# A change to a kernel

A Trainium2 kernel in raw Bass. Each change is traced through the code before it is run; then its result is given, and at the end why.

## The inputs

The reference program's inputs, by name, type and shape:

~~~text
x: float32 [16, 56, 128]
ctx_1024: float32 [16, 1500, 128]
fside_SxS2_0: float32 [56, 1500]
L0_attn_Wq: float32 [128, 128]
L0_attn_Wk: float32 [128, 128]
L0_attn_Wv: float32 [128, 128]
L0_attn_Wo: float32 [128, 128]
L0_xattn_W_q: float32 [128, 1024]
L0_xattn_W_k: float32 [128, 1024]
L0_xattn_W_v: float32 [128, 1024]
L0_xattn_W_out: float32 [1024, 128]
L0_xattn_b_out: float32 [128]
L0_ffn_gate_w: float32 [128, 8]
L0_ffn_w1: float32 [8, 128, 512]
L0_ffn_w2: float32 [8, 512, 128]
L1_attn_wq_c: float32 [128]
L1_attn_wq_b: float32 [128]
L1_attn_wk_c: float32 [128]
L1_attn_wk_b: float32 [128]
L1_attn_wv_c: float32 [128]
L1_attn_wv_b: float32 [128]
L1_attn_wo_c: float32 [128]
L1_attn_wo_b: float32 [128]
L1_xattn_W_q: float32 [128, 128]
L1_xattn_b_q: float32 [128]
L1_xattn_W_k: float32 [128, 128]
L1_xattn_b_k: float32 [128]
L1_xattn_W_v: float32 [128, 128]
L1_xattn_b_v: float32 [128]
L1_xattn_W_o: float32 [128, 128]
L1_xattn_b_o: float32 [128]
L1_ffn_Wg: float32 [128, 8]
L1_ffn_bg: float32 [8]
L1_ffn_Wt: float32 [128, 1]
L1_ffn_bt: float32 [1]
L1_ffn_W1: float32 [8, 128, 512]
L1_ffn_b1: float32 [8, 512]
L1_ffn_W2: float32 [8, 512, 128]
L1_ffn_b2: float32 [8, 128]
~~~

## The kernel

This version passes the check below. Parts that the changes do not touch are left out, as marked.

~~~python
import math
import numpy as np
import concourse.bass as bass
from concourse import mybir
from contextlib import ExitStack
B, S, D = 16, 56, 128
NTOK = B * S
HALF = NTOK // 2
HB = B // 2
NH = 16
HQ = NH * S
NT = HQ // 128
HD = D // NH
XD = 64
S2 = 1500
KC = 125
NC = S2 // KC
KB = 500
NKB = S2 // KB
E = 8
FF = 512
NF = FF // 128
CAP = 2 * S // E
EPS = 1e-5
THRESHOLD = 0.125
GA, GB = 4, 3
QCOLS = (128, 96)
WCOLS = E + 1
HL_COLS = 4 * S2 + 4 * HQ + 2 * NC * 128 + 6 * 512 + S2 + HQ
CONST_LOADS = 6
SA_LOADS, XA_LOADS, FFN_LOADS = 12, 9, 6 + B
def decoder_kernel(nc, t, out):
    fp32, fp32r = mybir.dt.float32, mybir.dt.float32r
    ALU, ACT, AX = mybir.AluOpType, mybir.ActivationFunctionType, mybir.AxisListType.X
    ctx = ExitStack()
    with ctx:
        def sb(name, shape, dt=fp32):
            return ctx.enter_context(nc.sbuf_tensor(name, shape, dt))
        def sem(name):
            return ctx.enter_context(nc.semaphore(name))
# ... lines 41 to 54 left out
        xa_bias = sb("xa_bias", [128, 5])
# ... lines 56 to 60 left out
        X = sb("X", [128, NTOK])
        sm_stat = sb("sm_stat", [128, 2, 4, NT])
        QO = sb("QO", [128, B, HQ])
        ctxT = sb("ctxT", [128, S2])
        ctxV = sb("ctxV", [128, NC, 128])
        prob = [sb("prob_a", [128, GA, S2]), sb("prob_b", [128, GB, S2])]
        part_max = sb("part_max", [128, 2, NKB])
        neg_max = sb("neg_max", [128, NT])
        row_sum = sb("row_sum", [128, NT])
        row_inv = sb("row_inv", [128, NT])
        inv_diag = [sb(f"inv_diag{i}", [128, 4, 128]) for i in range(2)]
        inv_cols = sb("inv_cols", [128, 512])
        HL = sb("HL", [128, HL_COLS], fp32r)
        hl_taken = [0]
        def halved(rows, cols):
            at = hl_taken[0]
            hl_taken[0] += cols
            assert hl_taken[0] <= HL_COLS, hl_taken
            return HL[0:rows, at:at + cols]
        kH, kL, qH, qL = ([halved(128, n) for i in range(2)] for n in (S2, S2, HQ, HQ))
# ... lines 81 to 83 left out
        bias_sel = halved(128, HQ)
        w1 = [ctxT[:, i * FF:(i + 1) * FF] for i in range(2)]
        w2 = [ctxV[:, i * NF:(i + 1) * NF, :] for i in range(2)]
        hidden = prob[0][:, :, 0:NTOK]
        QO_flat = QO[:, :, :].rearrange("p b q -> p (b q)")
        taken = [0]
        def carve(rows, cols):
            at = taken[0]
            taken[0] += cols
            assert taken[0] <= B * HQ
            return QO_flat[0:rows, at:at + cols]
# ... lines 95 to 98 left out
        pT = [carve(128, 512) for i in range(3)]
# ... lines 100 to 123 left out
        XC, SQ, XN = (prob1[:, i * NTOK:(i + 1) * NTOK] for i in range(3))
# ... lines 125 to 127 left out
        PS = ctx.enter_context(nc.psum_tensor("PS", [128, 8, 512], fp32))
        PSF = PS[:, :, :].rearrange("p a b -> p (a b)")
        def two(bank):
            return PS[:, bank:bank + 2, 0:HALF]
        def halves(x):
            return x.rearrange("p (a b) -> p a b", a=2)
# ... lines 134 to 141 left out
        pool_step = sem("pool_step")
# ... lines 143 to 145 left out
        fold_mm, fold_ev = sem("fold_mm"), sem("fold_ev")
        bias_split = sem("bias_split")
        names = ("q diag scores mx exp tr trc pv idiag inv invc norm out "
                 "qh trh tra keh kspl vspl kmm kev vmm vev vo qp qpa qpd").split()
        xa = [{n: sem(f"xa{l}_{n}") for n in names} for l in range(2)]
        ld_k = [sem(f"ld_k{l}") for l in range(2)]
        ld_v = sem("ld_v")
# ... lines 153 to 156 left out
            def __init__(self):
                self.count = 0
            def link(self, eng, ins):
                ins.then_inc(dve_step, 1)
                self.count = self.count + 1
                eng.wait_ge(dve_step, self.count)
# ... lines 163 to 178 left out
        def norm_scalar(act, n):
            act.wait_ge(ln_centred, n + 1)
            nc.scalar.activation(SQ[:, :], XC[:, :], ACT.Square).then_inc(ln_squared, 1)
            act.wait_ge(ln_var, n + 1)
            nc.scalar.activation(halves(SQ[:, :]), two(2), ACT.Sqrt, bias=eps[:, 0:1]).then_inc(ln_std, 1)
        def norm_vector(dve, n, chain):
            dve.wait_ge(ln_mean, n + 1)
            nc.vector.tensor_tensor(halves(XC[:, :]), halves(X[:, :]), two(0), ALU.subtract)\
                .then_inc(ln_centred, 1)
            dve.wait_ge(ln_std, n + 1)
            chain.link(dve, nc.vector.reciprocal(SQ[:, :], SQ[:, :]))
            nc.vector.tensor_tensor(XN[:, :], XC[:, :], SQ[:, :], ALU.mult).then_inc(xn_ready, 1)
        def wait_past(eng, signal, b, back):
            if not isinstance(b, int) or b >= back:
                eng.wait_ge(signal, b - (back - 1))
        def live(b):
            return not isinstance(b, int) or 0 <= b < B
        def rounds(eng, step):
            for i in range(4):
                step(i, i % 2)
            with eng.Fori(4, B - 3, 2) as i:
                step(i, 0)
                step(i + 1, 1)
            for i in range(B - 2, B + 2):
                step(i, i % 2)
# ... lines 204 to 218 left out
            def scores(b, p):
                wait_past(pe, m["sub"], b, 2)
                pe.wait_ge(m["diag"], b + 1)
                for j in range(NT):
                    mm = nc.tensor.matmul(PS[:, p, j * S:(j + 1) * S], q_diag[p][:, j * 128:(j + 1) * 128],
                                          k_all[:, bass.ds(b * S, S)], start=True, stop=True)
                mm.then_inc(m["scores"], 1)
            def turn(b, p):
                pe.wait_ge(m["norm"], b + 1)
                base = (2 + 2 * p) * 512
                for j in range(NT):
                    mm = nc.tensor.transpose(PSF[:, base + j * 128:base + (j + 1) * 128],
                                             sm_p[p][:, j * S:j * S + 128], ident[:, :])
                mm.then_inc(m["tr"], 1)
            def await_values(b):
                pe.wait_ge(m["vnow"], b + 1)
                pe.wait_ge(m["trc"], b + 1)
                wait_past(pe, m["att"], b, 2)
            def values(b, p):
                for j in range(4):
                    r = slice(32 * j, 32 * j + 32)
                    mm = nc.tensor.matmul(PS[r, 6 + p, 0:4 * S], v_now[p][:, r],
                                          sm_pT[p][:, j * 4 * S:(j + 1) * 4 * S], start=True, stop=True)
                mm.then_inc(m["pv"], 1)
            scores(0, 0)
            scores(1, 1)
            def step(i, p):
                if live(i + 2):
                    scores(i + 2, p)
                if live(i - 2):
                    await_values(i - 2)
                if live(i - 1):
                    turn(i - 1, 1 - p)
                if live(i - 2):
                    values(i - 2, p)
# ... lines 254 to 263 left out
            def diagonal(b, p):
                wait_past(pool, m["scores"], b, 2)
                q = q_all[:, bass.ds(b * S, S)].rearrange("p (a q) -> p a q", a=1)
                nc.gpsimd.tensor_tensor(
                    q_diag[p][:, :].rearrange("p (h q) -> p h q", h=NH), q.broadcast_to([128, NH, S]),
                    head_mask[:, :].rearrange("p (h a) -> p h a", a=1).broadcast_to([128, NH, S]),
                    ALU.mult).then_inc(m["diag"], 1)
# ... lines 271 to 285 left out
            def exps(b, p):
                act.wait_ge(m["sub"], b + 1)
                wait_past(act, m["norm"], b, 2)
                nc.scalar.activation(sm_d[p][:, :, :], sm_d[p][:, :, :], ACT.Exp).then_inc(m["exp"], 1)
            def copy_probs(b, p):
                act.wait_ge(m["tr"], b + 1)
                wait_past(act, m["pv"], b, 2)
                base = (2 + 2 * p) * 512
                nc.scalar.activation(sm_pT[p][:, 0:HQ], PSF[0:S, base:base + HQ], ACT.Copy).then_inc(m["trc"], 1)
            def take_values(b, p):
                wait_past(act, m["pv"], b, 2)
                nc.scalar.activation(v_now[p][:, :], v_flat[:, bass.ds(b * D, D)], ACT.Copy).then_inc(m["vnow"], 1)
            def copy_out(b, p):
                act.wait_ge(m["pv"], b + 1)
                nc.scalar.activation(att[:, bass.ds(b * 4 * S, 4 * S)], PS[:, 6 + p, 0:4 * S], ACT.Copy)\
                    .then_inc(m["att"], 1)
            act.wait_ge(m["qkv"], 3)
            exps(0, 0)
            def step(i, p):
                if live(i + 1):
                    exps(i + 1, 1 - p)
                if live(i - 2):
                    copy_out(i - 2, p)
                if live(i - 1):
                    take_values(i - 1, 1 - p)
                    copy_probs(i - 1, 1 - p)
            rounds(act, step)
        def self_vector(dve, l, chain):
# ... lines 314 to 343 left out
            def stat(p, k):
                return sm_stat[:, p, k, :]
            def spread(x):
                return x.rearrange("p (j a) -> p j a", a=1).broadcast_to([128, NT, S])
            def centre(b, p):
                dve.wait_ge(m["scores"], b + 1)
                sc = PS[:, p, 0:NT * S].rearrange("p (j k) -> p j k", j=NT)
                chain.link(dve, nc.vector.tensor_reduce(stat(p, 0), sc, AX, ALU.max))
                wait_past(dve, m["norm"], b, 2)
                nc.vector.tensor_tensor(sm_d[p][:, :, :], sc, spread(stat(p, 0)), ALU.subtract)\
                    .then_inc(m["sub"], 1)
            def normalise(b, p):
                dve.wait_ge(m["exp"], b + 1)
                chain.link(dve, nc.vector.tensor_reduce(stat(p, 1), sm_d[p][:, :, :], AX, ALU.add))
                chain.link(dve, nc.vector.reciprocal(stat(p, 2), stat(p, 1)))
                wait_past(dve, m["tr"], b, 2)
                nc.vector.tensor_tensor(sm_p[p][:, 0:NT * S].rearrange("p (j s) -> p j s", j=NT), sm_d[p][:, :, :], spread(stat(p, 2)), ALU.mult)\
                    .then_inc(m["norm"], 1)
            centre(0, 0)
            start = chain.count
            def step(i, p):
                if live(i):
                    chain.count = i * 3 + start
                if live(i + 1):
                    centre(i + 1, 1 - p)
                if live(i):
                    normalise(i, p)
            rounds(dve, step)
            dve.wait_ge(m["out"], 1)
            if l == 0:
                nc.vector.tensor_tensor(halves(X[:, :]), halves(X[:, :]), two(0), ALU.add).then_inc(x_ready, 1)
            else:
                nc.vector.scalar_tensor_tensor(halves(X[:, :]), two(0), sa_bias[:, 3:4], halves(X[:, :]),
                                               ALU.add, ALU.add).then_inc(x_ready, 1)
        def fold_tensor(pe):
            pe.wait_ge(ld_fold, 16 * 4)
            for k in range(8):
                odd, r = k // 2 % 2, slice(XD * (k // 2 % 2), XD * (k // 2 % 2) + XD)
                for j in range(4):
                    pair = 4 * (k % 2) + j
                    mm = nc.tensor.matmul(PS[:, k, j * 128:(j + 1) * 128], fold_in[r, 2 * (k // 4), pair, :],
                                          fold_in[r, 2 * (k // 4) + 1, pair, :], start=True, stop=True)
                mm.then_inc(fold_mm, 1)
        def fold_scalar(act):
            for k in range(8):
                act.wait_ge(fold_mm, k + 1)
                dst = (qk_fold, vo_fold)[k // 4][:, :, :].rearrange("p (g a) c -> p a g c", a=2)
                nc.scalar.activation(dst[:, k // 2 % 2, 4 * (k % 2):4 * (k % 2) + 4, :],
                                     PS[:, k, :].rearrange("p (h c) -> p h c", h=4), ACT.Copy,
                                     scale=XD ** -0.5 if k < 4 else 1.0).then_inc(fold_ev, 1)
        def bias_vector(dve, chain):
            f, s = prob0[:, 0:S2], prob0[:, S2:S2 + HQ]
            dve.wait_ge(ld_bias, 48)
            nc.vector.tensor_copy(bias_sel, s)
            chain.link(dve, nc.vector.tensor_copy(bias_rows, f))
            nc.vector.tensor_tensor(bias_rows[64:128, :], f[64:128, :], bias_rows[64:128, :].bitcast(fp32),
                                    ALU.subtract).then_inc(bias_split, 1)
        def cross_tensor(pe, l, n):
            m = xa[l]
            pe.wait_ge(xn_ready, n + 1)
            if l == 0:
                pe.wait_ge(fold_ev, 8)
                for h in range(NH):
                    p = h % 2
                    if h >= 2:
                        pe.wait_ge(m["qpa" if p == 0 else "qpd"], h // 2)
                    for a in range(2):
                        mm = nc.tensor.matmul(PS[:, 2 * p + a, 0:HALF], qk_fold[:, h, :],
                                              XN[:, a * HALF:(a + 1) * HALF], start=True, stop=True)
                    mm.then_inc(m["qp"], 1)
                pe.wait_ge(m["qpa"], NH // 2)
                pe.wait_ge(m["qpd"], NH // 2)
                pe.wait_ge(bias_split, 1)
            else:
                pe.wait_ge(ld_xa, 16 * XA_LOADS)
                for a in range(2):
                    mm = nc.tensor.matmul(PS[:, a, 0:HALF], xa_w[:, 0, :], XN[:, a * HALF:(a + 1) * HALF],
                                          start=True, stop=True)
                mm.then_inc(m["qp"], 1)
                pe.wait_ge(m["qpd"], 1)
            def project(b, par, piece):
                if piece == 0:
                    pe.wait_ge(ld_k[1], (b + 1) * 16)
                    wait_past(pe, m["invc"], 2 * b, 4)
                    if not isinstance(b, int) or b:
                        pe.wait_ge(m["vev"], 3 * b)
                if piece == 3:
                    wait_past(pe, m["invc"], 2 * b, 3)
                if piece < 3:
                    if piece:
                        pe.wait_ge(m["kev"], 3 * b + piece)
                    nc.tensor.matmul(PS[:, 7, 0:KB], xa_w[:, 1, :], ctxT[:, piece * KB:(piece + 1) * KB],
                                     start=True, stop=True).then_inc(m["kmm"], 1)
                else:
                    if piece == 3:
                        pe.wait_ge(m["kev"], 3 * b + 3)
                    else:
                        pe.wait_ge(m["vev"], 3 * b + piece - 3)
                    for j in range(4):
                        c = 4 * (piece - 3) + j
                        mm = nc.tensor.matmul(PS[0:KC, 7, j * 128:(j + 1) * 128],
                                              ctxT[:, c * KC:(c + 1) * KC], xa_w[:, 2, :],
                                              start=True, stop=True)
                    mm.then_inc(m["vmm"], 1)
            def scores(b, par, s):
                if s == 0:
                    pe.wait_ge(m["q"], b + 1)
                    if l == 0:
                        pe.wait_ge(m["kspl"], b + 1)
                    else:
                        pe.wait_ge(m["kev"], 3 * b + 3)
                wait_past(pe, m["exp"], NT * b + s, 1)
                rows = slice(s * 128, (s + 1) * 128)
                for j in range(NKB):
                    cols = slice(j * KB, (j + 1) * KB)
                    dst = PS[:, j, 0:KB]
                    nc.tensor.matmul(dst, qH[par][:, rows], kH[par][:, cols], start=True, stop=False)
                    nc.tensor.matmul(dst, qH[par][:, rows], kL[par][:, cols], start=False, stop=False)
                    mm = nc.tensor.matmul(dst, qL[par][:, rows], kH[par][:, cols], start=False, stop=l == 1)
                    if l == 0:
                        mm = nc.tensor.matmul(dst, bias_sel[:, rows], bias_rows[:, cols], start=False, stop=True)
                    mm.then_inc(m["scores"], 1)
            def transposes(b, g, k):
                at = 2 * NC * b + NC * g + k
                size = (GA, GB)[g]
                if k == 0:
                    pe.wait_ge(m["exp"], NT * b + (GA if g == 0 else NT))
                if l == 0:
                    wait_past(pe, m["trc"], at, 2)
                else:
                    wait_past(pe, m["tra" if k % 2 else "trc"], NC * b + NC // 2 * g + k // 2, 1)
                for j in range(size):
                    mm = nc.tensor.transpose(PS[0:KC, 3 + k % 2, j * 128:(j + 1) * 128],
                                             prob[g][:, j, k * KC:(k + 1) * KC], ident[:, :])
                mm.then_inc(m["tr"], 1)
            def product(b, par, g, k):
                at = 2 * NC * b + NC * g + k
# ... lines 481 to 483 left out
                if l == 0:
                    if g == 0 and k % 4 == 0:
                        pe.wait_ge(m["vspl"], 3 * b + k // 4 + 1)
                    pe.wait_ge(m["trc"], at + 1)
                    dst, n, p = PS[:, 5 + g, 0:128 * size], 128 * size, k % 3
                    v_hi, v_lo = vH[0:KC, k, :], vL[0:KC, k, :]
# ... lines 490 to 493 left out
                else:
                    if g == 0 and k == 0:
                        pe.wait_ge(m["vev"], 3 * b + 3)
                    pe.wait_ge(m["tra" if k % 2 else "trc"], NC * b + NC // 2 * g + k // 2 + 1)
                    n = QCOLS[g]
                    for j in range(4):
                        r = slice(32 * j, 32 * j + 32)
# ... lines 501 to 503 left out
            def sums(b, g):
                size = (GA, GB)[g]
                pe.wait_ge(m["idiag"], 2 * b + g + 1)
                wait_past(pe, m["invc"], 2 * b + g, 1)
                if l == 1 and not (isinstance(b, int) and b + (2 if g else 1) >= B):
                    pe.wait_ge(m["kev" if g else "vev"], 3 * b + (9 if g else 6))
                if l == 0:
                    mm = nc.tensor.matmul(PS[:, 7, 0:128 * size], ones[:, :],
# ... lines 512 to 522 left out
                mm.then_inc(m["inv"], 1)
            def chunk(b, par, g, k, first):
                transposes(b, g, k)
                if k >= 2:
                    product(b, par, g, k - 2)
                elif not first:
                    pb, pp, pg = (b, par, 0) if g else (b - 1, 1 - par, 1)
                    product(pb, pp, pg, NC - 2 + k)
                    if k == 1:
                        sums(pb, pg)
            def batch(b, par):
                first = isinstance(b, int) and b == 0
                last = isinstance(b, int) and b == B - 1
                for s in range(NT):
                    scores(b, par, s)
                    if s < GA and not first:
                        for k in range(3 * s, 3 * s + 3):
                            chunk(b - 1, 1 - par, 1, k, False)
                    if s >= GA:
                        for k in range(4 * (s - GA), 4 * (s - GA) + 4):
                            chunk(b, par, 0, k, first)
                    if l == 1 and not last and s != 3:
                        project(b + 1, 1 - par, s if s < 3 else s - 1)
# ... lines 546 to 573 left out
        def cross_gpsimd(pool, l):
# ... lines 575 to 584 left out
            else:
                pool.wait_ge(m["qpa"], NH // 2)
                pool.wait_ge(m["qpd"], NH // 2)
            steps = [0]
            def once(x):
                o = ones[0:x.shape[0], 0:1]
                if len(x.shape) == 3:
                    o = o.rearrange("p (a b) -> p a b", a=1)
                return o.broadcast_to(list(x.shape))
            def link(ins):
                ins.then_inc(pool_step, 1)
                pool_count[0] = pool_count[0] + 1
                steps[0] += 1
                pool.wait_ge(pool_step, pool_count[0])
            def halve(hi, lo, x, last):
                link(nc.gpsimd.tensor_tensor(hi, x, once(x), ALU.mult))
                nc.gpsimd.tensor_tensor(lo, x, hi.bitcast(fp32), ALU.subtract).then_inc(last, 1)
            def queries(b, par):
                wait_past(pool, m["scores"], 21 * b, 22)
                if l == 0:
                    nc.gpsimd.tensor_copy(qH[par], QO_flat[:, bass.ds(b * HQ, HQ)]).then_inc(m["qh"], 1)
                else:
                    q = q_all[:, bass.ds(b * S, S)].rearrange("p (a q) -> p a q", a=1)
                    link(nc.gpsimd.tensor_tensor(
                        q_diag1.rearrange("p (h q) -> p h q", h=NH), q.broadcast_to([128, NH, S]),
                        head_mask[:, :].rearrange("p (h a) -> p h a", a=1).broadcast_to([128, NH, S]),
                        ALU.mult))
                    by4 = q_diag1.rearrange("p (j c) -> p j c", j=4)
                    for g, (lo, n) in enumerate(((0, 128), (128, 96))):
                        dst = slice(0, 512) if g == 0 else slice(512, HQ)
                        link(nc.gpsimd.tensor_tensor(qH[par][:, dst].rearrange("p (j c) -> p j c", j=4),
                                                     by4[:, :, lo:lo + n], once(by4[:, :, lo:lo + n]), ALU.mult))
                        ins = nc.gpsimd.tensor_tensor(
                            qL[par][:, dst].rearrange("p (j c) -> p j c", j=4), by4[:, :, lo:lo + n],
                            qH[par][:, dst].bitcast(fp32).rearrange("p (j c) -> p j c", j=4), ALU.subtract)
                    ins.then_inc(m["q"], 1)
                    pool.wait_ge(m["q"], b + 1)
            def context_T(b, par):
                pool.wait_ge(ld_k[0], (b + 1) * 16)
                halve(kH[par], kL[par], ctxT[:, :], m["kspl"])
            def context(b):
                pool.wait_ge(ld_v, (b + 1) * 16)
                for i in range(3):
                    wait_past(pool, m["pv"], 2 * NC * b + 4 * i, 9)
                    c = slice(4 * i, 4 * i + 4)
                    halve(vH[0:KC, c, :], vL[0:KC, c, :], ctxV[0:KC, c, :], m["vspl"])
            def batch(b, par):
                if not (isinstance(b, int) and b == B - 1):
                    queries(b + 1, 1 - par)
                    if l == 0:
                        context_T(b + 1, 1 - par)
                if l == 0:
                    context(b)
            queries(0, 0)
            if l == 0:
                context_T(0, 0)
            batch(0, 0)
            batch(1, 1)
            batch(2, 0)
            steps[0] = 0
            start = pool_count[0]
            per_batch = 4 if l == 0 else 3
            with pool.Fori(3, B - 2, 2) as i:
                pool_count[0] = (i - 3) * per_batch + start
                batch(i, 1)
# ... lines 650 to 653 left out
        def cross_sync(sp, l):
            m = xa[l]
            def load(b):
                if l == 0:
                    wait_past(sp, m["kspl"], b, 1)
                else:
                    wait_past(sp, m["vmm"], 3 * b, 1)
                sp.dma_start(ctxT[:, :], t["ctx_T"][bass.ds(b, 1), :, :].rearrange("a p n -> (a p) n"))\
                    .then_inc(ld_k[l], 16)
                if l == 0:
                    wait_past(sp, m["vspl"], 3 * b, 1)
                    sp.dma_start(ctxV[0:KC, :, :],
                                 t["ctx_1024"][bass.ds(b, 1), :, :].rearrange("a (c p) d -> (a p) c d", p=KC))\
                        .then_inc(ld_v, 16)
# ... lines 668 to 672 left out
        def cross_scalar(act, l):
            m = xa[l]
            if l == 0:
                for h in range(0, NH, 2):
                    act.wait_ge(m["qp"], h + 1)
                    for a in range(2):
                        ins = nc.scalar.activation(
                            QO[:, a * HB:(a + 1) * HB, h * S:(h + 1) * S],
                            PS[:, a, 0:HALF].rearrange("p (b s) -> p b s", b=HB), ACT.Copy)
                    ins.then_inc(m["qpa"], 1)
            def keys(b, par, piece):
                act.wait_ge(m["kmm"], 3 * b + piece + 1)
                if piece == 0:
                    wait_past(act, m["scores"], 21 * b, 22)
                nc.scalar.activation(kH[par][:, piece * KB:(piece + 1) * KB], PS[:, 7, 0:KB], ACT.Identity,
                                     bias=xa_bias[:, 1:2]).then_inc(m["keh"], 1)
            def copy_chunk(b, g, k):
                if l == 1 and k % 2 == 0:
                    return
                at = 2 * NC * b + NC * g + k
                n = 128 * (GA, GB)[g]
                act.wait_ge(m["tr"], at + 1)
                wait_past(act, m["pv"], at, 3)
                if l == 0:
                    nc.scalar.activation(pH[k % 3][0:KC, 0:n], PS[0:KC, 3 + k % 2, 0:n], ACT.Copy)\
                        .then_inc(m["trh"], 1)
                else:
                    nc.scalar.activation(pT[k % 3][0:KC, 0:n], PS[0:KC, 4, 0:n], ACT.Copy).then_inc(m["tra"], 1)
            def exps(b, par, s):
                g = 0 if s < GA else 1
                act.wait_ge(m["mx"], NT * b + s + 1)
                if s == 0:
                    wait_past(act, m["tr"], 2 * NC * b, 1 + NC)
                if s == GA:
                    wait_past(act, m["tr"], 2 * NC * b, 1)
                if s == 0 or s == GA:
                    wait_past(act, m["idiag"], 2 * b + g, 2)
                nc.scalar.activation(prob[g][:, s - GA * g, :].rearrange("p (j k) -> p j k", j=NKB),
                                     PS[:, 0:NKB, 0:KB], ACT.Exp, bias=neg_max[:, s:s + 1],
                                     accum_out=row_sum[:, s:s + 1]).then_inc(m["exp"], 1)
            def copy_inv(b, g):
                n = 128 * (GA, GB)[g] if l == 0 else QCOLS[g]
                act.wait_ge(m["inv"], 2 * b + g + 1)
                wait_past(act, m["norm"], 2 * b + g, 1)
                nc.scalar.activation(inv_cols[:, 0:n], PS[:, 7, 0:n], ACT.Copy).then_inc(m["invc"], 1)
            def chunk(b, g, k, first):
                copy_chunk(b, g, k)
                if k == 1 and not first:
                    copy_inv(*((b, 0) if g else (b - 1, 1)))
            def batch(b, par):
                first = isinstance(b, int) and b == 0
                last = isinstance(b, int) and b == B - 1
                for s in range(NT):
                    if s < GA:
                        todo = [] if first else [(b - 1, 1, k, False) for k in range(3 * s, 3 * s + 3)]
                    else:
                        todo = [(b, 0, k, first) for k in range(4 * (s - GA), 4 * (s - GA) + 4)]
                    for c in todo[:1]:
                        chunk(*c)
                    exps(b, par, s)
                    for c in todo[1:]:
                        chunk(*c)
                    if l == 1 and not last and s < 3:
                        keys(b + 1, 1 - par, s)
            if l == 1:
                for piece in range(3):
                    keys(0, 0, piece)
            batch(0, 0)
            batch(1, 1)
            batch(2, 0)
# ... lines 743 to 749 left out
        def cross_vector(dve, l, chain):
            m = xa[l]
            if l == 0:
                for h in range(1, NH, 2):
                    dve.wait_ge(m["qp"], h + 1)
                    for a in range(2):
                        ins = nc.vector.tensor_copy(
                            QO[:, a * HB:(a + 1) * HB, h * S:(h + 1) * S],
                            PS[:, 2 + a, 0:HALF].rearrange("p (b s) -> p b s", b=HB))
                    ins.then_inc(m["qpd"], 1)
            else:
                dve.wait_ge(m["qp"], 1)
                nc.vector.tensor_scalar(halves(q_all[:, :]), two(0), xa_bias[:, 0:1], HD ** -0.5,
                                        ALU.add, ALU.mult).then_inc(m["qpd"], 1)
            def keys(b, par, piece):
                dve.wait_ge(m["keh"], 3 * b + piece + 1)
                c = slice(piece * KB, (piece + 1) * KB)
                nc.vector.scalar_tensor_tensor(kL[par][:, c], PS[:, 7, 0:KB], xa_bias[:, 1:2],
                                               kH[par][:, c].bitcast(fp32), ALU.add, ALU.subtract)\
                    .then_inc(m["kev"], 1)
            def values(b, par, piece):
                dve.wait_ge(m["vmm"], 3 * b + piece + 1)
                if piece == 0:
                    wait_past(dve, m["pv"], 2 * NC * b, 2 * NC + 1)
                nc.vector.tensor_tensor(
                    vals[par][0:KC, 4 * piece:4 * piece + 4, :],
                    PS[0:KC, 7, :].rearrange("p (c d) -> p c d", c=4),
                    xa_bv[0:KC, :].rearrange("p (a d) -> p a d", a=1).broadcast_to([KC, 4, D]),
                    ALU.add).then_inc(m["vev"], 1)
            def maxima(b, s):
                for j in range(NKB):
                    dve.wait_ge(m["scores"], 21 * b + NKB * s + j + 1)
                    ins = nc.vector.tensor_reduce(part_max[:, s % 2, j:j + 1], PS[:, j, 0:KB], AX, ALU.max)
                    if j < NKB - 1:
                        ins.then_inc(dve_step, 1)
                        chain.count = chain.count + 1
                chain.link(dve, ins)
                wait_past(dve, m["exp"], NT * b + s, NT)
                nc.vector.tensor_reduce(neg_max[:, s:s + 1], part_max[:, s % 2, :], AX, ALU.max, negate=True)\
                    .then_inc(m["mx"], 1)
            def copy_chunk(b, g, k):
                at = 2 * NC * b + NC * g + k
                n = 128 * (GA, GB)[g]
                if l == 0:
                    dve.wait_ge(m["trh"], at + 1)
                    wait_past(dve, m["pv"], at, 3)
                    nc.vector.tensor_tensor(pL[k % 3][0:KC, 0:n], PS[0:KC, 3 + k % 2, 0:n],
                                            pH[k % 3][0:KC, 0:n].bitcast(fp32), ALU.subtract)\
                        .then_inc(m["trc"], 1)
                elif k % 2 == 0:
                    dve.wait_ge(m["tr"], at + 1)
                    wait_past(dve, m["pv"], at, 3)
                    nc.vector.tensor_copy(pT[k % 3][0:KC, 0:n], PS[0:KC, 3, 0:n]).then_inc(m["trc"], 1)
            def reciprocals(b, g):
                lo, size = (0, GA) if g == 0 else (GA, GB)
                dve.wait_ge(m["exp"], NT * b + lo + size)
                chain.link(dve, nc.vector.reciprocal(row_inv[:, lo:lo + size], row_sum[:, lo:lo + size]))
                wait_past(dve, m["inv"], 2 * b + g, 2)
                nc.vector.tensor_tensor(
                    inv_diag[g][:, 0:size, :],
                    ident[:, :].rearrange("p (a c) -> p a c", a=1).broadcast_to([128, size, 128]),
                    row_inv[:, lo:lo + size].rearrange("p (j a) -> p j a", a=1).broadcast_to([128, size, 128]),
                    ALU.mult).then_inc(m["idiag"], 1)
            def scale_out(b, g):
                lo, size = (0, GA) if g == 0 else (GA, GB)
                dve.wait_ge(m["invc"], 2 * b + g + 1)
                dve.wait_ge(m["pv"], 2 * NC * b + NC * g + NC)
                n = 128 * size if l == 0 else QCOLS[g]
                dst = QO_flat[:, bass.ds(b * HQ + lo * 128, n)] if l == 0 else \
                    out_q[:, bass.ds(b * 4 * S + (QCOLS[0] if g else 0), n)]
                nc.vector.tensor_tensor(dst, PS[:, 5 + g, 0:n], inv_cols[:, 0:n], ALU.mult).then_inc(m["norm"], 1)
            def chunk(b, g, k, first):
                copy_chunk(b, g, k)
                if k == 2 and not first:
                    scale_out(*((b, 0) if g else (b - 1, 1)))
                if k == NC - 1:
                    reciprocals(b, g)
            def queries(b, par):
                dve.wait_ge(m["qh"], b + 1)
                nc.vector.tensor_tensor(qL[par], QO_flat[:, bass.ds(b * HQ, HQ)], qH[par].bitcast(fp32),
                                        ALU.subtract).then_inc(m["q"], 1)
            def batch(b, par):
                first = isinstance(b, int) and b == 0
                last = isinstance(b, int) and b == B - 1
                for s in range(NT):
                    maxima(b, s)
                    if l == 0 and s == 3 and not last:
                        queries(b + 1, 1 - par)
                    if s < GA and not first:
                        for k in range(3 * s, 3 * s + 3):
                            chunk(b - 1, 1, k, False)
                    if s >= GA:
                        for k in range(4 * (s - GA), 4 * (s - GA) + 4):
                            chunk(b, 0, k, first)
                    if l == 1 and not last and s < 3:
                        keys(b + 1, 1 - par, s)
                    if l == 1 and not last and s > 3:
                        values(b + 1, 1 - par, s - 4)
            if l == 1:
                for piece in range(3):
                    keys(0, 0, piece)
                for piece in range(3):
                    values(0, 0, piece)
            else:
                queries(0, 0)
            batch(0, 0)
            batch(1, 1)
            batch(2, 0)
            per_batch = 3 * NT + 2
            start = chain.count
            with dve.Fori(3, B - 2, 2) as i:
                chain.count = (i - 3) * per_batch + start
# ... lines 862 to 923 left out
        def experts_sync(sp, l):
            m = ff[l]
            def load(e, par):
                wait_past(sp, m["y"], e, 2)
                w1s = t["L0_ffn_w1" if l == 0 else "L1_ffn_W1"]
                w2s = t["L0_ffn_w2" if l == 0 else "L1_ffn_W2"]
                sp.dma_start(w1[par], w1s[bass.ds(e, 1), :, :].rearrange("a c f -> (a c) f"))\
                    .then_inc(ld_w[l][par], 16)
                sp.dma_start(w2[par], w2s[bass.ds(e, 1), :, :].rearrange("a (g p) d -> (a p) g d", p=128))\
                    .then_inc(ld_w[l][par], 16)
            if l == 0:
                sp.wait_ge(xa[0]["kspl"], B)
                sp.wait_ge(xa[0]["vspl"], 3 * B)
            else:
                sp.wait_ge(xa[1]["vmm"], 3 * B)
            load(0, 0)
            load(1, 1)
            with sp.Fori(2, E - 1, 2) as i:
                load(i, 0)
                load(i + 1, 1)
        def experts_scalar(act, l):
# ... lines 945 to 951 left out
            def expert(e, par):
                for f in range(NF):
                    act.wait_ge(m["h"], NF * e + f + 1)
                    if f == 0:
                        wait_past(act, m["y"], e, 1)
                    bias = b1[:, l, bass.ds(e * NF + f, 1)]
                    nc.scalar.activation(halves(hidden[:, f, :]), two(2 * (f % 2)), func, bias=bias)\
                        .then_inc(m["hact"], 1)
                act.wait_ge(m["wmm"], e + 1)
                wait_past(act, m["ymul"], e + l, 2 + l)
                nc.scalar.activation(halves(w_cols[:, par, :]), two(6), ACT.Copy).then_inc(m["wcols"], 1)
            expert(0, 0)
            expert(1, 1)
# ... lines 965 to 967 left out
        def experts_vector(dve, l, chain):
            m = ff[l]
            ng = E if l == 0 else WCOLS
            G = gate[:, :, 0:E]
            def per_batch(x):
                return x.rearrange("p (b a) -> p b a", a=1).broadcast_to([S, B, E])
            st = [gate_stat[:, k, :] for k in range(4)]
# ... lines 975 to 1025 left out
            def select(e, par):
                wait_past(dve, m["wmm"], e, 2)
                nc.vector.tensor_scalar(w_blk_e[:, par, :], w_blk[:, :, :].rearrange("p b s -> p (b s)"),
                                        expert_mask[:, bass.ds(e, 1)], None, ALU.mult).then_inc(m["wsel"], 1)
# ... lines 1030 to 1077 left out
        def _(pool):
            pool.wait_ge(ld_const, 16 * CONST_LOADS)
            self_gpsimd(pool, 0)
            cross_gpsimd(pool, 0)
            self_gpsimd(pool, 1)
            cross_gpsimd(pool, 1)
# ... lines 1084 to 1166 left out
def kernel(**inputs):
# ... lines 1168 to 1209 left out
    t = {k[3:]: nc.dram_tensor(k, a.shape, mybir.dt.from_np(a.dtype), kind="ExternalInput").ap()
         for k, a in arrays.items()}
    out = nc.dram_tensor("out_0", (D, NTOK), mybir.dt.float32, kind="ExternalOutput").ap()
# ... lines 1213 to 1217 left out
~~~

## The check

Each version is built for the chip and then run in the instruction-level simulator with its race detector on. The run must end, and the outputs must be finite and agree with the reference within bounds. A version can fail by a data race, a semaphore race, a deadlock, NaN or inf, wrong values, a read of memory that it has not written, or a refusal by the build. The simulator fills memory that was never written with NaN and refuses most reads of bytes that still belong to an earlier tile.

## Change 1, to the kernel above

~~~diff
--- before.py
+++ after.py
@@ -66,6 +66,7 @@
         prob = [sb("prob_a", [128, GA, S2]), sb("prob_b", [128, GB, S2])]
         part_max = sb("part_max", [128, 2, NKB])
         neg_max = sb("neg_max", [128, NT])
+        part_sum = sb("part_sum", [128, NT, NKB])
         row_sum = sb("row_sum", [128, NT])
         row_inv = sb("row_inv", [128, NT])
         inv_diag = [sb(f"inv_diag{i}", [128, 4, 128]) for i in range(2)]
@@ -84,6 +85,7 @@
         bias_sel = halved(128, HQ)
         w1 = [ctxT[:, i * FF:(i + 1) * FF] for i in range(2)]
         w2 = [ctxV[:, i * NF:(i + 1) * NF, :] for i in range(2)]
+        k_now = ctxV[:, :, :].rearrange("p c d -> p (c d)")[:, 0:S2]
         hidden = prob[0][:, :, 0:NTOK]
         QO_flat = QO[:, :, :].rearrange("p b q -> p (b q)")
         taken = [0]
@@ -146,7 +148,7 @@
         fold_mm, fold_ev = sem("fold_mm"), sem("fold_ev")
         bias_split = sem("bias_split")
         names = ("q diag scores mx exp tr trc pv idiag inv invc norm out "
-                 "qh trh tra keh kspl vspl kmm kev vmm vev vo qp qpa qpd").split()
+                 "qh trh tra kspl vspl kmm kev vmm vev vo qp qpa qpd").split()
         xa = [{n: sem(f"xa{l}_{n}") for n in names} for l in range(2)]
         ld_k = [sem(f"ld_k{l}") for l in range(2)]
         ld_v = sem("ld_v")
@@ -398,6 +400,11 @@
             chain.link(dve, nc.vector.tensor_copy(bias_rows, f))
             nc.vector.tensor_tensor(bias_rows[64:128, :], f[64:128, :], bias_rows[64:128, :].bitcast(fp32),
                                     ALU.subtract).then_inc(bias_split, 1)
+        def by_scalar(g, k):
+            return k % 4 in (0, 3) if g == 0 else k % 3 in (0, 2)
+        def copied(m, b, g, k):
+            mine = [(h, c) for h in range(2) for c in range(NC) if by_scalar(h, c) == by_scalar(g, k)]
+            return m["tra" if by_scalar(g, k) else "trc"], len(mine) * b + mine.index((g, k)) + 1
         def cross_tensor(pe, l, n):
             m = xa[l]
             pe.wait_ge(xn_ready, n + 1)
@@ -448,15 +455,12 @@
             def scores(b, par, s):
                 if s == 0:
                     pe.wait_ge(m["q"], b + 1)
-                    if l == 0:
-                        pe.wait_ge(m["kspl"], b + 1)
-                    else:
-                        pe.wait_ge(m["kev"], 3 * b + 3)
-                wait_past(pe, m["exp"], NT * b + s, 1)
+                    pe.wait_ge(m["kspl"], b + 1)
                 rows = slice(s * 128, (s + 1) * 128)
                 for j in range(NKB):
                     cols = slice(j * KB, (j + 1) * KB)
                     dst = PS[:, j, 0:KB]
+                    wait_past(pe, m["exp"], NKB * (NT * b + s) + j, NKB)
                     nc.tensor.matmul(dst, qH[par][:, rows], kH[par][:, cols], start=True, stop=False)
                     nc.tensor.matmul(dst, qH[par][:, rows], kL[par][:, cols], start=False, stop=False)
                     mm = nc.tensor.matmul(dst, qL[par][:, rows], kH[par][:, cols], start=False, stop=l == 1)
@@ -467,11 +471,15 @@
                 at = 2 * NC * b + NC * g + k
                 size = (GA, GB)[g]
                 if k == 0:
-                    pe.wait_ge(m["exp"], NT * b + (GA if g == 0 else NT))
+                    pe.wait_ge(m["exp"], NKB * (NT * b + (GA if g == 0 else NT)))
                 if l == 0:
                     wait_past(pe, m["trc"], at, 2)
-                else:
-                    wait_past(pe, m["tra" if k % 2 else "trc"], NC * b + NC // 2 * g + k // 2, 1)
+                elif k >= 2:
+                    pe.wait_ge(*copied(m, b, g, k - 2))
+                elif g == 1:
+                    pe.wait_ge(*copied(m, b, 0, k - 2 + NC))
+                elif not isinstance(b, int) or b:
+                    pe.wait_ge(*copied(m, b - 1, 1, k - 2 + NC))
                 for j in range(size):
                     mm = nc.tensor.transpose(PS[0:KC, 3 + k % 2, j * 128:(j + 1) * 128],
                                              prob[g][:, j, k * KC:(k + 1) * KC], ident[:, :])
@@ -494,7 +502,7 @@
                 else:
                     if g == 0 and k == 0:
                         pe.wait_ge(m["vev"], 3 * b + 3)
-                    pe.wait_ge(m["tra" if k % 2 else "trc"], NC * b + NC // 2 * g + k // 2 + 1)
+                    pe.wait_ge(*copied(m, b, g, k))
                     n = QCOLS[g]
                     for j in range(4):
                         r = slice(32 * j, 32 * j + 32)
@@ -619,9 +627,13 @@
                             qH[par][:, dst].bitcast(fp32).rearrange("p (j c) -> p j c", j=4), ALU.subtract)
                     ins.then_inc(m["q"], 1)
                     pool.wait_ge(m["q"], b + 1)
-            def context_T(b, par):
-                pool.wait_ge(ld_k[0], (b + 1) * 16)
-                halve(kH[par], kL[par], ctxT[:, :], m["kspl"])
+            def keys(b, par):
+                if l == 0:
+                    pool.wait_ge(ld_k[0], (b + 1) * 16)
+                    halve(kH[par], kL[par], ctxT[:, :], m["kspl"])
+                else:
+                    pool.wait_ge(m["kev"], NKB * b + NKB)
+                    halve(kH[par], kL[par], k_now, m["kspl"])
             def context(b):
                 pool.wait_ge(ld_v, (b + 1) * 16)
                 for i in range(3):
@@ -631,19 +643,17 @@
             def batch(b, par):
                 if not (isinstance(b, int) and b == B - 1):
                     queries(b + 1, 1 - par)
-                    if l == 0:
-                        context_T(b + 1, 1 - par)
+                    keys(b + 1, 1 - par)
                 if l == 0:
                     context(b)
             queries(0, 0)
-            if l == 0:
-                context_T(0, 0)
+            keys(0, 0)
             batch(0, 0)
             batch(1, 1)
             batch(2, 0)
             steps[0] = 0
             start = pool_count[0]
-            per_batch = 4 if l == 0 else 3
+            per_batch = 4
             with pool.Fori(3, B - 2, 2) as i:
                 pool_count[0] = (i - 3) * per_batch + start
                 batch(i, 1)
@@ -680,14 +690,14 @@
                             QO[:, a * HB:(a + 1) * HB, h * S:(h + 1) * S],
                             PS[:, a, 0:HALF].rearrange("p (b s) -> p b s", b=HB), ACT.Copy)
                     ins.then_inc(m["qpa"], 1)
-            def keys(b, par, piece):
-                act.wait_ge(m["kmm"], 3 * b + piece + 1)
+            def keys(b, piece):
+                act.wait_ge(m["kmm"], NKB * b + piece + 1)
                 if piece == 0:
-                    wait_past(act, m["scores"], 21 * b, 22)
-                nc.scalar.activation(kH[par][:, piece * KB:(piece + 1) * KB], PS[:, 7, 0:KB], ACT.Identity,
-                                     bias=xa_bias[:, 1:2]).then_inc(m["keh"], 1)
+                    wait_past(act, m["kspl"], b, 1)
+                nc.scalar.activation(k_now[:, piece * KB:(piece + 1) * KB], PS[:, 7, 0:KB], ACT.Identity,
+                                     bias=xa_bias[:, 1:2]).then_inc(m["kev"], 1)
             def copy_chunk(b, g, k):
-                if l == 1 and k % 2 == 0:
+                if l == 1 and not by_scalar(g, k):
                     return
                 at = 2 * NC * b + NC * g + k
                 n = 128 * (GA, GB)[g]
@@ -697,19 +707,21 @@
                     nc.scalar.activation(pH[k % 3][0:KC, 0:n], PS[0:KC, 3 + k % 2, 0:n], ACT.Copy)\
                         .then_inc(m["trh"], 1)
                 else:
-                    nc.scalar.activation(pT[k % 3][0:KC, 0:n], PS[0:KC, 4, 0:n], ACT.Copy).then_inc(m["tra"], 1)
-            def exps(b, par, s):
+                    nc.scalar.activation(pT[k % 3][0:KC, 0:n], PS[0:KC, 3 + k % 2, 0:n], ACT.Copy)\
+                        .then_inc(m["tra"], 1)
+            def exps(b, s, j):
                 g = 0 if s < GA else 1
-                act.wait_ge(m["mx"], NT * b + s + 1)
-                if s == 0:
-                    wait_past(act, m["tr"], 2 * NC * b, 1 + NC)
-                if s == GA:
-                    wait_past(act, m["tr"], 2 * NC * b, 1)
-                if s == 0 or s == GA:
-                    wait_past(act, m["idiag"], 2 * b + g, 2)
-                nc.scalar.activation(prob[g][:, s - GA * g, :].rearrange("p (j k) -> p j k", j=NKB),
-                                     PS[:, 0:NKB, 0:KB], ACT.Exp, bias=neg_max[:, s:s + 1],
-                                     accum_out=row_sum[:, s:s + 1]).then_inc(m["exp"], 1)
+                if j == 0:
+                    act.wait_ge(m["mx"], NT * b + s + 1)
+                    if s == 0:
+                        wait_past(act, m["tr"], 2 * NC * b, 1 + NC)
+                    if s == GA:
+                        wait_past(act, m["tr"], 2 * NC * b, 1)
+                    if s == 0 or s == GA:
+                        wait_past(act, m["idiag"], 2 * b + g, 2)
+                nc.scalar.activation(prob[g][:, s - GA * g, j * KB:(j + 1) * KB], PS[:, j, 0:KB], ACT.Exp,
+                                     bias=neg_max[:, s:s + 1],
+                                     accum_out=part_sum[:, s, j:j + 1]).then_inc(m["exp"], 1)
             def copy_inv(b, g):
                 n = 128 * (GA, GB)[g] if l == 0 else QCOLS[g]
                 act.wait_ge(m["inv"], 2 * b + g + 1)
@@ -727,16 +739,23 @@
                         todo = [] if first else [(b - 1, 1, k, False) for k in range(3 * s, 3 * s + 3)]
                     else:
                         todo = [(b, 0, k, first) for k in range(4 * (s - GA), 4 * (s - GA) + 4)]
+                    between = (2, 3) if l == 0 else (2, 2)
                     for c in todo[:1]:
                         chunk(*c)
-                    exps(b, par, s)
-                    for c in todo[1:]:
+                    exps(b, s, 0)
+                    for c in todo[1:between[0]]:
                         chunk(*c)
+                    exps(b, s, 1)
+                    for c in todo[between[0]:between[1]]:
+                        chunk(*c)
+                    exps(b, s, 2)
                     if l == 1 and not last and s < 3:
-                        keys(b + 1, 1 - par, s)
+                        keys(b + 1, s)
+                    for c in todo[between[1]:]:
+                        chunk(*c)
             if l == 1:
                 for piece in range(3):
-                    keys(0, 0, piece)
+                    keys(0, piece)
             batch(0, 0)
             batch(1, 1)
             batch(2, 0)
@@ -761,12 +780,6 @@
                 dve.wait_ge(m["qp"], 1)
                 nc.vector.tensor_scalar(halves(q_all[:, :]), two(0), xa_bias[:, 0:1], HD ** -0.5,
                                         ALU.add, ALU.mult).then_inc(m["qpd"], 1)
-            def keys(b, par, piece):
-                dve.wait_ge(m["keh"], 3 * b + piece + 1)
-                c = slice(piece * KB, (piece + 1) * KB)
-                nc.vector.scalar_tensor_tensor(kL[par][:, c], PS[:, 7, 0:KB], xa_bias[:, 1:2],
-                                               kH[par][:, c].bitcast(fp32), ALU.add, ALU.subtract)\
-                    .then_inc(m["kev"], 1)
             def values(b, par, piece):
                 dve.wait_ge(m["vmm"], 3 * b + piece + 1)
                 if piece == 0:
@@ -784,7 +797,7 @@
                         ins.then_inc(dve_step, 1)
                         chain.count = chain.count + 1
                 chain.link(dve, ins)
-                wait_past(dve, m["exp"], NT * b + s, NT)
+                wait_past(dve, m["exp"], NKB * (NT * b + s) + NKB - 1, NKB * NT)
                 nc.vector.tensor_reduce(neg_max[:, s:s + 1], part_max[:, s % 2, :], AX, ALU.max, negate=True)\
                     .then_inc(m["mx"], 1)
             def copy_chunk(b, g, k):
@@ -796,13 +809,15 @@
                     nc.vector.tensor_tensor(pL[k % 3][0:KC, 0:n], PS[0:KC, 3 + k % 2, 0:n],
                                             pH[k % 3][0:KC, 0:n].bitcast(fp32), ALU.subtract)\
                         .then_inc(m["trc"], 1)
-                elif k % 2 == 0:
+                elif not by_scalar(g, k):
                     dve.wait_ge(m["tr"], at + 1)
                     wait_past(dve, m["pv"], at, 3)
-                    nc.vector.tensor_copy(pT[k % 3][0:KC, 0:n], PS[0:KC, 3, 0:n]).then_inc(m["trc"], 1)
+                    nc.vector.tensor_copy(pT[k % 3][0:KC, 0:n], PS[0:KC, 3 + k % 2, 0:n]).then_inc(m["trc"], 1)
             def reciprocals(b, g):
                 lo, size = (0, GA) if g == 0 else (GA, GB)
-                dve.wait_ge(m["exp"], NT * b + lo + size)
+                dve.wait_ge(m["exp"], NKB * (NT * b + lo + size))
+                chain.link(dve, nc.vector.tensor_reduce(row_sum[:, lo:lo + size], part_sum[:, lo:lo + size, :],
+                                                        AX, ALU.add))
                 chain.link(dve, nc.vector.reciprocal(row_inv[:, lo:lo + size], row_sum[:, lo:lo + size]))
                 wait_past(dve, m["inv"], 2 * b + g, 2)
                 nc.vector.tensor_tensor(
@@ -841,13 +856,9 @@
                     if s >= GA:
                         for k in range(4 * (s - GA), 4 * (s - GA) + 4):
                             chunk(b, 0, k, first)
-                    if l == 1 and not last and s < 3:
-                        keys(b + 1, 1 - par, s)
                     if l == 1 and not last and s > 3:
                         values(b + 1, 1 - par, s - 4)
             if l == 1:
-                for piece in range(3):
-                    keys(0, 0, piece)
                 for piece in range(3):
                     values(0, 0, piece)
             else:
@@ -855,7 +866,7 @@
             batch(0, 0)
             batch(1, 1)
             batch(2, 0)
-            per_batch = 3 * NT + 2
+            per_batch = 3 * NT + 4
             start = chain.count
             with dve.Fori(3, B - 2, 2) as i:
                 chain.count = (i - 3) * per_batch + start
@@ -936,6 +947,7 @@
                 sp.wait_ge(xa[0]["vspl"], 3 * B)
             else:
                 sp.wait_ge(xa[1]["vmm"], 3 * B)
+                sp.wait_ge(xa[1]["kspl"], B)
             load(0, 0)
             load(1, 1)
             with sp.Fori(2, E - 1, 2) as i:
~~~

### Trace

1. Hunks in order.
- `part_sum` is a new SBUF buffer [128, 7, 3] fp32.
- `k_now` is a view of the first 1500 columns of `ctxV`.
- The `keh` semaphore goes.
- `by_scalar` and `copied` are new. They choose the copying engine, the semaphore (`tra` or `trc`) and the count.
- PE `scores`: layer 1 now waits on `kspl`, and the `exp` wait moves inside the bank loop.
- `transposes` uses the new `exp` scale and `copied`, and `product` uses `copied`.
- Pool `keys` splits `k_now` in layer 1, and `per_batch` is 4.
- ACT `keys` writes `k_now` and increments `kev`. `copy_chunk` may read bank 3 or 4. `exps` becomes one call per bank into `part_sum`, and the batch order changes.
- DVE loses `keys`, has a new `exp` wait in `maxima`, and gains a `tensor_reduce` in `reciprocals`. Its `per_batch` is 3*NT+4.
- SP expert loads also wait for `kspl`.

2. Space and names. `part_sum` adds 21*4 = 84 bytes per partition. The full total cannot be formed because buffers are left out, and the growth is small. `ctxV` holds 12*128 = 1536 columns and the view takes 1500, so it is in range. `keh` has no printed user left.

3. Does the per-bank `exp` wait match the bank? The index is 3(7b+s)+j with back 3, giving a wait for 3(7b+s-1)+j+1.
- b=0, s=0 skips. s=1, j=0 waits 1, which is exps(0,0,0). s=1, j=2 waits 3. b=3, s=0, j=1 waits 3*20+2 = 62, which is exps(2,6,1).
- PE therefore rewrites bank j only after ACT has finished reading bank j. `maxima` finished earlier still, since `exps` j=0 waits `mx`, and `mx` follows `chain.link` on all three reductions. DVE reads bank j of step s+1 only after its `scores` increment, so DVE and ACT are never in one of these banks together.

4. Are the other `exp` counts scaled?
- `transposes` waits 3(7b+4) or 3(7b+7), and `reciprocals` waits 3(7b+lo+size), the same numbers.
- `maxima` waits 21b+3s+2-20 = 3(7(b-1)+s)+3. At b=1, s=0 this is 3, the last use of `neg_max[0]` by batch 0. At b=0, s=6 the index is 20 and is skipped, as there is no earlier user.
- All printed users of the cross `exp` agree.

5. Who protects `part_sum`? ACT writes columns (s, j) through `accum_out`. All 12 columns of group 0 or 9 of group 1 are written before the reduce, by the `exp` wait. ACT's overwrite in the next batch is behind `wait_past(act, m["idiag"], 2 * b + g, 2)`, value 2(b-1)+g+1. That `idiag` increment comes after the linked reduce. The reduce reads [128,4,3] along X and writes [128,4]. The read of `row_sum` by the reciprocal is closed by `chain.link`, a semaphore wait, which is one of the cures that the Trainium skill's VectorE page gives for a same-engine read after write.

6. Chain constants. DVE per batch: 7 maxima with 3 increments = 21, and two `reciprocals` with 2 links = 4, so 25 = 3*7+4. Pool layer 0: one in keys, three in context = 4. Pool layer 1: one plus two in queries, one in keys = 4. Both match `per_batch`, so loop waits from b=3 on use exact values.

7. Do `copied` counts follow issue order? Group 0 scalar chunks are 0,3,4,7,8,11 (6); group 1 scalar chunks are 0,2,3,5,6,8,9,11 (8). So `tra` rises 14 per batch and `trc` 6+4 = 10. Both engines walk (b,0,*) then (b,1,*), which is the order of `mine`.
- Example: (2,1,2) is scalar, with 14*2+7+1 = 36. Before it come 28 for two batches, 6 for group 0, one for k=0; its own is the 36th.
- Bank 3+k%2 was last used by chunk k-2, and NC is even, so k=0 of group 1 looks to (b,0,10). With b=0, g=0, k<2 nothing is waited, because there is no earlier cross user.

8. Slots `pT[k % 3]` may be written by either engine. Each writer waits `wait_past(..., m["pv"], at, 3)`, value at-2, so product at-3 has completed. That product had waited for the former writer's copy. Write after write is thus ordered through PE.

9. Is `k_now` safe? Write: ACT after `kmm`. Read: Pool after `kev` ≥ 3b+3. Overwrite: ACT piece 0 of batch b waits `kspl` ≥ b, which follows both Pool reads of batch b-1; the first is linked. Pieces 1 and 2 follow on ACT. Before layer 1, `ctxV` held layer 0's w2. PE's matmuls complete in program order, so `kmm` 1 comes after its reads of w2. Afterwards w2 is loaded after `sp.wait_ge(xa[1]["kspl"], B)`. Whether any left-out line places another live layer 1 buffer in `ctxV` is not printed.

10. Is `kH`/`kL` protected after losing the `scores` wait in ACT? Pool `queries(b)` first waits `scores` ≥ 21b-21, all scores of batch b-2, and `keys(b)` follows it on the Pool sequencer. PE waits `kspl` b+1 before its first score. The parity buffers hold. Operands of `halve` are SBUF only, so Pool touches no PSUM, and `once(x)` is two-dimensional here.

11. Bank 7. Project pieces 1, 2 and 3 wait `kev` 3b+1, 3b+2, 3b+3, now incremented by the ACT read itself; the removed DVE read needs no guard. Piece 0 waits `invc` and `vev`. `sums(b,1)` runs in batch b+1 at s=4 and waits `kev` 3b+9, the pieces of b+2 that ACT copied at s=0..2 of that batch. `sums(b,0)` runs in batch b+1 at s=0 and waits `vev` 3b+6, written in batch b at s=4..6. Both are reachable.

12. Deadlock from ACT's new order? Layer 1, middle batch b, s=0. ACT: chunk 0, exps 0, copy_inv, exps 1, exps 2, keys(b+1,0), chunk 2. PE: scores, chunks 0, 1, 2, then project. Chunk 2's transpose needs copy 0, and its product needs copy 0; neither needs ACT's later chunk 2. So `kmm` arrives.
- s=1: PE chunk 4 needs copy 2, which ACT issues after keys(b+1,0), already supplied. Chunk 5 needs copy 3, first on ACT. Project 1 follows.
- s=2: transpose 7 needs copy 5, left behind from s=1 after keys 1; transpose 8 needs copy 6, first.
- s=4: transpose 2 needs copy 0, transpose 3 needs DVE's copy 1. s=6: transpose 9 needs copy 7 from s=5's tail, transpose 10 copy 8, transpose 11 DVE's copy 9.
- Layer 0 places chunk 3 of the step before exps 2. It needs `trc` of the first chunk, which DVE gives after `maxima(s)`, with no dependence on exps 2. The cycle does not form.
- Pool keys(b+1) needs ACT's s=2 of batch b. ACT needs only `kspl` b+1 there, which scores(b,0) already needed.

13. The tail lines of the cross functions, and parts of `product` and `sums`, are left out; nothing printed contradicts them. No fault was found. The riskiest new access is ACT's write of `k_now` over `ctxV`, closed by `wait_past(act, m["kspl"], b, 1)` and, at the end, by SP's `kspl` wait. The forecast is that the version passes, with residual risk in unseen aliases of `ctxV` and the space total.

Verdict before the run: it passes the check (chance of passing: 87 in 100).

### Result

The version passed the check.

## Why change 1 passed

A near version failed with a data race:

~~~text
RaceCondition: Single-core race (core 0)
WRITE(ctxV) without proper synchronization with prior op READ(ctxV) which is Pool instruction #296, but this WRITE is only synchronized with Pool instructions through #289. The current op is SDMA packets on HWDGE queue of SP (qSPDynamicHW) engines 0,1,2,3,4,5,6,7,8,9,10,11,12,13,14,15 (#81 on engine 0).
Prior Instruction I-564 :  PL TensorTensor wait:S[pool_step]>=R[Pool_tmp_561] out=[dt.float32r@HL_set+4500:[[18124, 128], [1, 1500]]] in=[dt.float32@ctxV_set:[[1536, 128], [1, 1500]], dt.float32@HL_set+1500:[[18124, 128], [1, 1500]]] op=AluOpType.subtract  update:S[xa1_kspl]++1
[cut]
~~~

From that version to this one:

~~~diff
--- before.py
+++ after.py
@@ -948,4 +948,5 @@
             else:
                 sp.wait_ge(xa[1]["vmm"], 3 * B)
+                sp.wait_ge(xa[1]["kspl"], B)
             load(0, 0)
             load(1, 1)
~~~

The easiest place to break is the end of layer 1's use of `ctxV`. This change makes `k_now` a view of `ctxV`. ACT fills it, and Pool's `halve(kH[par], kL[par], k_now, m["kspl"])` reads it twice. SP then loads expert weights `w2` into the same bytes.

The old wait `sp.wait_ge(xa[1]["vmm"], 3 * B)` asks for 48. PE's value pieces for b=15 wait for `kev` 48 and then for `vev` 46 and 47, and `kev` 48 is also where Pool's last split may only begin. So `vmm` orders nothing after Pool's reads in that last split. `sp.wait_ge(xa[1]["kspl"], B)` asks for 16, an increment carried by the last split's final subtract, so both reads are done before `load(0, 0)`.

The near version differs only in lacking that line. Its message names an SP HWDGE write of `ctxV` against Pool #296, I-564. That is a subtract reading 1500 columns of `ctxV`, writing `HL_set+4500` (`kL[1]`) and updating `xa1_kspl`. Parity 1 makes it likely the split for b=15, and the write is likely the first `w2` load.

The deciding rule, from the code and the message, is that a DMA overwriting a buffer that another engine reads needs a wait that covers the last reader's completion. In the earlier kernel no printed layer 1 line used `ctxV` before the expert loads, and `vmm` covered `ctxT`.

On a chip. No chip run of this version is shown, and a pass in the simulator leaves that open.

The trace in hindsight. The forecast was right. Step 9 decided it: it followed `k_now` from ACT's write through Pool's two reads to the `w2` load, and closed the load with SP's `kspl` wait, the line whose absence gives the race. Recounted: `exp` wait 62 at b=3, s=0, j=1; 25 DVE increments and 4 Pool increments per batch; 14 `tra` and 10 `trc` per batch, with (2,1,2) the 36th. Step 8 relies on `pv` increments in left-out `product` lines, and steps 2, 9 and 13 leave the space total, other `ctxV` aliases and the tails open. The pass settles these for the build and the simulator only.

To carry over. When a change gives an idle buffer a new reader on another engine, check that the next phase's DMA into those bytes waits for that reader's last completion, not only for the semaphore that guarded the neighbouring buffer.
